# A change to a kernel

A Trainium2 kernel in raw Bass. Each change is traced through the code before it is run; then its result is given, and at the end why.

## The inputs

From the reference program:

~~~python
kernel_name = 'mk_audio_tower_d1_tok_aud1d768_r4_2fd6ad'
~~~

The reference program's inputs, by name, type and shape:

~~~text
x: float32 [64, 4000]
L0_tok_conv_w0: float32 [128, 1, 10]
L0_tok_ln_g0: float32 [128]
L0_tok_ln_b0: float32 [128]
L0_tok_conv_w1: float32 [128, 128, 3]
L0_tok_ln_g1: float32 [128]
L0_tok_ln_b1: float32 [128]
L0_tok_conv_w2: float32 [128, 128, 3]
L0_tok_ln_g2: float32 [128]
L0_tok_ln_b2: float32 [128]
L0_tok_conv_w3: float32 [128, 128, 3]
L0_tok_ln_g3: float32 [128]
L0_tok_ln_b3: float32 [128]
L0_tok_conv_w4: float32 [128, 128, 3]
L0_tok_ln_g4: float32 [128]
L0_tok_ln_b4: float32 [128]
L0_tok_conv_w5: float32 [128, 128, 2]
L0_tok_ln_g5: float32 [128]
L0_tok_ln_b5: float32 [128]
L0_tok_conv_w6: float32 [128, 128, 2]
L0_tok_ln_g6: float32 [128]
L0_tok_ln_b6: float32 [128]
L0_tok_fln_g: float32 [128]
L0_tok_fln_b: float32 [128]
L0_tok_proj_w: float32 [128, 192]
L0_tok_proj_b: float32 [192]
L0_attn_Wq: float32 [192, 192]
L0_attn_bq: float32 [192]
L0_attn_Wk: float32 [192, 192]
L0_attn_bk: float32 [192]
L0_attn_Wv: float32 [192, 192]
L0_attn_bv: float32 [192]
L0_attn_Wo: float32 [192, 192]
L0_attn_bo: float32 [192]
L0_ffn_router_w: float32 [192, 8]
L0_ffn_w_gate: float32 [8, 192, 192]
L0_ffn_w_up: float32 [8, 192, 192]
L0_ffn_w_down: float32 [8, 192, 192]
L0_ffn_ws_gate: float32 [192, 768]
L0_ffn_ws_up: float32 [192, 768]
L0_ffn_ws_down: float32 [768, 192]
L0_ffn_sg_w: float32 [192, 1]
L0_ffn_sg_b: float32 [1]
~~~

## The kernel

This version passes the check below. Parts that the changes do not touch are left out, as marked.

~~~python
from contextlib import ExitStack
from typing import NamedTuple
import concourse.bass as bass
import numpy as np
from concourse import mybir
F32 = mybir.dt.float32
BF16 = mybir.dt.bfloat16
ALU = mybir.AluOpType
ACT = mybir.ActivationFunctionType
AX = mybir.AxisListType
P = 128
CLIPS, SAMPLES, FRAMES = 64, 4000, 12
TAPS0, STRIDE0 = 10, 5
HALF_START = 1920
HALF_SAMPLES = 2005
CHUNK = 20
CHUNK_SAMPLES = STRIDE0 * (CHUNK - 1) + TAPS0
CHUNK_STEP = STRIDE0 * CHUNK
ITERS = 10
RING0, RING1, STEP2 = 40, 20, 10
BATCH_T = 8
TAPS = {1: 3, 2: 3, 3: 3, 4: 3, 5: 2, 6: 2}
TILES = {3: 49, 4: 24, 5: 12, 6: 6}
BLOCK0 = {1: 0, 2: 3, 3: 6, 4: 9, 5: 12, 6: 14}
BLOCKS, EARLY_BLOCKS = 16, 6
EPS = 1e-5
E, HEADS, HD = 192, 12, 16
TOK = CLIPS * FRAMES
TT, NT = 96, 8
FT, NF = 128, 6
HALF = TOK // 2
EXPERTS = 8
HC, ROUTED_HC = 18, 12
SLOTS = [(1, 0, 4, 0), (2, 4, 4, 1), (1, 4, 4, 0), (2, 8, 2, 1),
         (1, 8, 4, 0), (1, 12, 4, 0), (2, 0, 4, 0), (1, 16, 4, 0)]
NS = len(SLOTS)
C1_SLOT = [0, 2, 4, 5, 7]
C2_FIRST, C2_MID, C2_LAST = 6, 1, 3
BANK = [0, 1, 2, 0, 1, 2, 0, 1]
BANK_USED = [2, 2, 5, 3, 3, 3, 3, 3]
BATCH = {0: 1, 2: 2, 3: 3, 5: 4, 6: 5}
FIRST_SLOTS = [s for s in range(NS) if SLOTS[s][3] == 0]
CH_STAGE, CH_TURN, CH_COPY, CH_GRAM, CH_QUAD, CH_SPLIT = (
    {0: 2, 3: 3}, {1: 2, 4: 3}, {2: 2, 5: 3}, {2: 2, 5: 3}, {3: 2, 6: 3}, {4: 2, 7: 3})
SPLIT_STEPS = 5
CONSTS = 5
TOK_CONSTS = 3
ATT_LOADS = 14
QKV_GROUPS = 16
CHUNK_ORDER = list(range(ROUTED_HC, HC)) + list(range(ROUTED_HC))
DOWN_BLOCKS = ROUTED_HC // 3 * 4 + HC - ROUTED_HC
DOWN = [(list(range(ROUTED_HC, HC)), list(range(DOWN_BLOCKS - (HC - ROUTED_HC), DOWN_BLOCKS)), 2 * (HC - ROUTED_HC))]
# ... lines 53 to 55 left out
def ffn_order():
    out, down = [], 0
    for v in range(2 * HC):
        out.append(("hidden", v))
        if down < len(DOWN) and DOWN[down][2] + 1 <= v:
            out.append(("down", down))
            down += 1
    return out + [("down", d) for d in range(down, len(DOWN))]
FFN_ORDER = ffn_order()
def number(i, s):
    if isinstance(i, int) and i == 0:
        return FIRST_SLOTS.index(s)
    return i * NS + (s - (NS - len(FIRST_SLOTS)))
# ... lines 69 to 81 left out
def group(i, s):
    first = isinstance(i, int) and i == 0
    if first and s not in FIRST_SLOTS:
        return None
    layer, t0, tiles, back = SLOTS[s]
    n = number(i, s)
    used = n - BANK_USED[s]
    if first:
        same = [number(0, z) for z in FIRST_SLOTS if z < s and BANK[z] == BANK[s]]
        used = same[-1] if same else None
    par = n % 2 if first else s % 2
    if layer == 1:
        q = t0 // 4
        inputs = [(2 * t - 2) % RING0 for t in range(t0, t0 + 4)]
        if q == 4:
            free = (number(i, C2_FIRST),)
        elif first:
            free = ()
        else:
            free = (number_before(i, C2_FIRST) if q == 0 else number(i, C2_MID if q < 3 else C2_LAST),)
        return Group(n, 1, inputs, RING0, t0, tiles, BANK[s], par, (), used, free, 5 * i + q + 1)
    inputs = [(2 * m - 1) % RING1 for m in range(t0, t0 + tiles)]
    q = (2 * (t0 + tiles - 1) + 1) // 4
    fed = number(i, C1_SLOT[q]) if back == 0 else number_before(i, C1_SLOT[q])
    return Group(n, 2, inputs, RING1, (i - back) * STEP2 + t0, tiles, BANK[s], par, (fed,), used, (), None)
def number_before(i, s):
    if isinstance(i, int):
        return number(i - 1, s)
    return i * NS + (s - (NS - len(FIRST_SLOTS)) - NS)
BEFORE_TAIL = len(FIRST_SLOTS) + NS * (ITERS - 1)
def tail():
# ... lines 113 to 121 left out
    order = []
    while todo:
        best = None
        for k, (layer, t, tiles) in enumerate(todo):
# ... lines 126 to 138 left out
        _, k, need = best
        layer, t, tiles = todo.pop(k)
        n = BEFORE_TAIL + len(order)
        base = STEP2 * (ITERS - 1) if layer == 2 else 0
        if layer == 2:
            inputs = [(2 * m - 1) % RING1 for m in range(t, t + tiles)]
        else:
            inputs = [2 * m + (layer == 3) for m in range(t, t + tiles)]
        order.append(Group(n, layer, inputs, RING1 if layer == 2 else 0, base + t, tiles,
                           (2 + len(order)) % 3, n % 2, (need,), n - 3, (), None))
        for m in range(tiles):
            made[layer, base + t + m] = n
    return order
TAIL = tail()
GROUPS = BEFORE_TAIL + len(TAIL)
def back(i, s, d):
    if isinstance(i, int) and i == 0:
        at = FIRST_SLOTS.index(s) - d
        return group(0, FIRST_SLOTS[at]) if at >= 0 else None
    z = (s - d) % NS
    if z <= s:
        return group(i, z)
    if isinstance(i, int):
        return group(i - 1, z)
    g = group(i, z)
    less = lambda v: None if v is None else v - NS
    return g._replace(n=number_before(i, z), fed=tuple(map(less, g.fed)), bank_free=less(g.bank_free),
                      out_free=tuple(map(less, g.out_free)),
                      out=g.out - STEP2 if g.layer == 2 else g.out)
def audio_tower(nc: bass.Bass, x, conv_w, w0_rows, pick_term, shift, columns, ident, ident_b, proj, proj_b, wq, wk, wv, wo,
                router, gate, up, down, clip_rows, clip_mask, head_rows, rank, out):
    with ExitStack() as ctx:
        def sb(name, shape, dt=F32):
            return ctx.enter_context(nc.sbuf_tensor(name, shape, dt))
        def sem(name):
            return ctx.enter_context(nc.semaphore(name))
# ... lines 175 to 179 left out
        w0 = sb("w0", [P, P])
# ... lines 181 to 185 left out
        w0T = sb("w0T", [P, TAPS0])
        gram = sb("gram", [TAPS0, TAPS0])
        shift_sb = sb("shift_sb", [TAPS0, 2 * CHUNK_STEP])
        gband = sb("gband", [CHUNK_SAMPLES, CHUNK * TAPS0])
        col = sb("col", [P, 16])
        id_f = sb("id_f", [P, P])
        id_b = sb("id_b", [P, P], BF16)
        neg_half, eps = sb("neg_half", [P, CHUNK]), sb("eps", [P, 4])
        stage = sb("stage", [P, 2, CHUNK_SAMPLES])
        stageT = sb("stageT", [CHUNK_SAMPLES, P])
        quad = sb("quad", [P, CHUNK, TAPS0])
        var0 = sb("var0", [P, CHUNK])
        vare0 = sb("vare0", [P, CHUNK])
        rstd0 = sb("rstd0", [P, CHUNK])
# ... lines 200 to 203 left out
        sq = sb("sq", [P, 2, 512])
# ... lines 205 to 237 left out
        heads_out = sb("heads_out", [TT, E])
        logits = sb("logits", [P, NF, EXPERTS + 1])
        prob, key, first, second, gates = (sb(n, [P, NF, EXPERTS]) for n in ("prob", "key", "first", "second", "gates"))
        small = sb("small", [P, 8, NF])
        silu = sq[:, :, 0:HALF]
        ps = ctx.enter_context(nc.psum_tensor("ps", [P, 8, 512], F32))
        prod = [ps[:, b, :] for b in range(3)]
        turn = ps[:, 3, :]
        c0_ps = ps[:, 4:6, :]
        term_ps = ps[:, 6, :].bitcast(BF16)
        chunk_ps = ps[:, 7, :]
        x_in, w0_in, cw_in, cw2_in, col_in = (sem(n) for n in ("x_in", "w0_in", "cw_in", "cw2_in", "col_in"))
        consts = sem("consts")
        w0_step = sem("w0_step")
        w0_turned, gram_made, gband_made, gband_ready = (
            sem(n) for n in ("w0_turned", "gram_made", "gband_made", "gband_ready"))
        cmean_step, cw_ready = sem("cmean_step"), sem("cw_ready")
        staged, stage_turned, stage_copied, gram_x = (
            sem(n) for n in ("staged", "stage_turned", "stage_copied", "gram_x"))
        quad_made, var0_made, vare0_made, rstd0_made, split_step = (
            sem(n) for n in ("quad_made", "var0_made", "vare0_made", "rstd0_made", "split_step"))
        terms_turned, terms_copied, conv0_done, act0_done = (
            sem(n) for n in ("terms_turned", "terms_copied", "conv0_done", "act0_done"))
        conv_done, sq_done, var_done, rstd_step, rstd_done, norm_done, turned, act_done = (
            sem(n) for n in ("conv_done", "sq_done", "var_done", "rstd_step", "rstd_done", "norm_done",
                             "turned", "act_done"))
# ... lines 264 to 282 left out
        def window(c):
            s = stage[:, c, :]
            return bass.AP(tensor=s.tensor, offset=s.offset, ap=[list(s.ap[0]), [STRIDE0, CHUNK], [1, TAPS0]])
        def tiles(buf, first, n):
            return buf[:, bass.ds(first * P, n * P)] if not isinstance(first, int) else buf[:, first * P:(first + n) * P]
        def wait(eng, s, value):
            if not isinstance(value, int) or value > 0:
                eng.wait_ge(s, value)
        def qkv_copy(g, copy):
            b = (4 + g) % 8
            if g < 12:
                dst, t = (qT if g < 6 else kT), g % 2
                return copy(dst[:, (g % 6) // 2, HALF * t:HALF * t + HALF], ps[:, b, 0:HALF])
            return copy(vext[:, 2 * (g - 12):2 * (g - 12) + 2, :, 0:HD],
                        ps[0:TT, b, 0:2 * E].rearrange("p (a h d) -> p a h d", h=HEADS, d=HD))
        moved = nc.dram_tensor("moved", (TOK, E), F32).ap()
# ... lines 299 to 332 left out
        def _(pe):
            def chunk_turn(c, par):
                pe.wait_ge(staged, c + 1)
                wait(pe, quad_made, c)
                nc.tensor.transpose(chunk_ps[0:CHUNK_SAMPLES, 0:P], stage[:, par, :], id_f[:, :]).then_inc(stage_turned, 1)
            def chunk_gram(c):
                pe.wait_ge(stage_copied, c + 1)
                nc.tensor.matmul(chunk_ps[:, P:P + CHUNK * TAPS0], stageT[:, :], gband[:, :],
                                 start=True, stop=True).then_inc(gram_x, 1)
            def batch_turn(b, m, chunks):
                pe.wait_ge(split_step, SPLIT_STEPS * chunks)
                wait(pe, terms_copied, m)
                t0 = BATCH_T * (b % 5)
                for k in range(BATCH_T // 2):
                    last = nc.tensor.transpose(term_ps[:, P * k:P * k + P],
                                               terms[:, t0 + 2 * k:t0 + 2 * k + 2, :].rearrange("p t k -> p (t k)"), id_b[:, :])
                last.then_inc(terms_turned, 1)
            def batch_multiply(m):
                pe.wait_ge(terms_copied, m + 1)
                wait(pe, act0_done, m)
                nc.tensor.matmul(c0_ps[:, 0, :], w0_stack[0:64, :], termsT[0:64, :], start=True, stop=True)
                nc.tensor.matmul(c0_ps[:, 1, :], w0_stack[64:128, :], termsT[64:128, :],
                                 start=True, stop=True).then_inc(conv0_done, 1)
            def multiply(g):
                if g.batch is not None:
                    pe.wait_ge(act0_done, g.batch)
                for n in g.fed:
                    pe.wait_ge(act_done, n + 1)
                if g.bank_free is not None:
                    pe.wait_ge(norm_done, g.bank_free + 1)
                src, taps = acts[g.layer - 1], TAPS[g.layer]
                for t, first in enumerate(g.inputs):
                    for k in range(taps):
                        at = (first + k) % g.wrap if g.wrap else first + k
                        last = nc.tensor.matmul(prod[g.bank][:, P * t:P * t + P], src[:, P * at:P * at + P],
                                                cw[:, BLOCK0[g.layer] + k, :], start=(k == 0), stop=(k == taps - 1))
                last.then_inc(conv_done, 1)
            def turn_group(g):
                pe.wait_ge(norm_done, g.n + 1)
                wait(pe, act_done, g.n)
                for t in range(g.tiles):
                    last = nc.tensor.transpose(turn[:, P * t:P * t + P], yn[:, g.par, P * t:P * t + P], id_f[:, :])
                last.then_inc(turned, 1)
            def step(i, s, last):
                m = 5 * i + BATCH[s] if s in BATCH and not (last and BATCH[s] == 5) else None
                if m is not None:
                    b = BATCH[s]
                    batch_turn(b, m, 2 * i + (1 if b < 2 else 2 if b < 5 else 3))
                g = group(i, s)
                if g is not None:
                    multiply(g)
                    g2 = back(i, s, 2)
                    if g2 is not None:
                        turn_group(g2)
                if m is not None:
                    batch_multiply(m)
                if not last:
                    if s in CH_TURN:
                        chunk_turn(2 * i + CH_TURN[s], CH_TURN[s] % 2)
                    if s in CH_GRAM:
                        chunk_gram(2 * i + CH_GRAM[s])
            pe.wait_ge(w0_in, 5 * 16)
            pe.wait_ge(w0_step, 3)
            nc.tensor.transpose(chunk_ps[:, 0:TAPS0], w0[0:TAPS0, :], id_f[0:TAPS0, 0:TAPS0]).then_inc(w0_turned, 1)
            pe.wait_ge(gram_made, 1)
            nc.tensor.matmul(chunk_ps[0:TAPS0, 32:32 + TAPS0], w0T[:, :], w0T[:, :], start=True, stop=True).then_inc(w0_turned, 1)
            pe.wait_ge(gram_made, 2)
            for t in range(CHUNK):
                at = CHUNK_STEP - STRIDE0 - STRIDE0 * t
                last = nc.tensor.matmul(chunk_ps[0:CHUNK_SAMPLES, P + TAPS0 * t:P + TAPS0 * t + TAPS0],
                                        shift_sb[:, at:at + CHUNK_SAMPLES], gram[:, :], start=True, stop=True)
            last.then_inc(gband_made, 1)
            pe.wait_ge(gband_ready, 1)
            for c in range(2):
                chunk_turn(c, c)
                chunk_gram(c)
            pe.wait_ge(w0_step, W0_SPLIT)
            batch_turn(0, 0, 1)
            batch_multiply(0)
            pe.wait_ge(consts, CONSTS)
            pe.wait_ge(cw_ready, 1)
            for s in range(NS):
                step(0, s, False)
            with pe.Fori(1, ITERS - 1) as i:
                for s in range(NS):
                    step(i, s, False)
            for s in range(NS):
# ... lines 420 to 454 left out
            def turn_tokens(which):
                for t in range(2):
                    pe.wait_ge(ln_norm, NT * which + 4 * (t + 1))
                    for a in range(4 * t, 4 * t + 4):
                        at = TT * (a % 4)
                        nc.tensor.transpose(ps[:, t, at:at + TT], y[:, a, 0:P], id_f[0:TT, 0:TT])
                        last = nc.tensor.transpose(ps[0:E - P, 2 + t, at:at + TT], y[:, a, P:E], id_f[0:TT, 0:TT])
                    last.then_inc(ln_turned, 1)
# ... lines 463 to 487 left out
            for step_a in range(NT + 3):
                a = step_a
                if a < NT:
                    wait(pe, shifted, a)
                    tok = slice(TT * a, TT * a + TT)
                    for c in range(3):
# ... lines 494 to 498 left out
                if 0 <= a < NT:
                    pe.wait_ge(exp_done, a + 1)
                    wait(pe, att_copied, a)
                    for h in range(HEADS):
                        last = nc.tensor.transpose(ps[0:TT, 4 + h // 4, TT * (h % 4):TT * (h % 4) + TT],
# ... lines 504 to 506 left out
                if 0 <= a < NT:
                    pe.wait_ge(heads_done, a + 1)
                    nc.tensor.transpose(ps[:, 7, 256:256 + TT], heads_out[:, 0:P], id_f[0:TT, 0:TT])
                    nc.tensor.transpose(ps[0:E - P, 7, 256 + TT:256 + 2 * TT], heads_out[:, P:E],
                                        id_f[0:TT, 0:TT]).then_inc(heads_turned, 1)
                a = step_a - 2
                if 0 <= a < NT:
                    pe.wait_ge(att_copied, a + 1)
                    wait(pe, heads_copied, 2 * a)
                    for h in range(HEADS):
                        head = 4 * (h % 3) + h // 3
# ... lines 518 to 538 left out
            def hidden_units(v):
                c, t = CHUNK_ORDER[v // 2], v % 2
                wait(pe, hid_ready, v - 1)
                tok = slice(HALF * t, HALF * t + HALF)
                for k, w in enumerate((wg_sb, wu_sb)):
                    o = ps[:, 2 * (v % 2) + k, 0:HALF]
                    nc.tensor.matmul(o, w[0][:, P * c:P * c + P], yT_a[:, tok], start=True, stop=False)
                    last = nc.tensor.matmul(o, w[1][:, P * c:P * c + P], yT_b[:, tok], start=False, stop=True)
                last.then_inc(hid_done, 1)
            def down_products(d):
                chunks, blocks, need = DOWN[d]
                pe.wait_ge(hid_ready, need)
                for f in range(NF):
                    if f % 2 == 0:
# ... lines 553 to 565 left out
        def _(act):
            def square(g):
                act.wait_ge(conv_done, g.n + 1)
                wait(act, var_done, g.n - 1)
                nc.scalar.activation(sq[:, g.par, 0:g.tiles * P], prod[g.bank][:, 0:g.tiles * P], ACT.Square,
                                     scale=P ** -0.5).then_inc(sq_done, 1)
            def gelu(g):
                act.wait_ge(turned, g.n + 1)
                for n in g.out_free:
                    act.wait_ge(conv_done, n + 1)
                nc.scalar.activation(tiles(acts[g.layer], g.out, g.tiles), turn[:, 0:g.tiles * P], ACT.Gelu,
                                     bias=col[:, 8 + g.layer:9 + g.layer], scale=col[:, g.layer:g.layer + 1]).then_inc(act_done, 1)
            def gelu0(b, m, free):
                act.wait_ge(conv0_done, m + 1)
                if free is not None:
                    act.wait_ge(conv_done, free + 1)
                t0 = BATCH_T * (b % 5)
                ring = early[:, t0 * P:(t0 + BATCH_T) * P].rearrange("p (k two l) -> p two k l", two=2, l=P)
                nc.scalar.activation(ring, c0_ps[:, :, :].rearrange("p two (k l) -> p two k l", l=P), ACT.Gelu,
                                     bias=col[:, 8:9], scale=col[:, 0:1]).then_inc(act0_done, 1)
            def step(i, s, last):
                g = group(i, s)
                if g is not None and (g1 := back(i, s, 1)) is not None:
                    square(g1)
                z = s - 1
                if z in BATCH and not (last and BATCH[z] == 5):
                    b = BATCH[z]
                    if b == 5:
                        free = number(i, C1_SLOT[1])
                    elif b == 4:
                        free = number(i, C1_SLOT[0])
                    else:
                        free = None if isinstance(i, int) and i == 0 else number_before(i, C1_SLOT[b + 1])
                    gelu0(b, 5 * i + b, free)
                if g is not None and (g3 := back(i, s, 3)) is not None:
                    gelu(g3)
# ... lines 602 to 636 left out
            def copy_tokens(which):
                for t in range(2):
                    act.wait_ge(ln_turned, 2 * which + t + 1)
                    nc.scalar.activation(yT_a[:, HALF * t:HALF * t + HALF], ps[:, t, 0:HALF], ACT.Copy).then_inc(yTa_ready, 1)
# ... lines 641 to 644 left out
            for step_a in range(NT + 3):
# ... lines 646 to 656 left out
                if 0 <= a < NT:
                    act.wait_ge(att_turned, a + 1)
                    wait(act, values_done, a)
                    nc.scalar.activation(attT[:, :, :].rearrange("p (b h) k -> p b (h k)", b=3), ps[0:TT, 4:7, 0:4 * TT],
                                         ACT.Copy).then_inc(att_copied, 1)
# ... lines 662 to 665 left out
            for v in range(2 * HC):
                act.wait_ge(hid_done, v + 1)
                wait(act, hid_ready, v - 1)
                nc.scalar.activation(silu[:, v % 2, :], ps[:, 2 * (v % 2), 0:HALF], ACT.Silu).then_inc(silu_done, 1)
        @block.gpsimd
        def _(pool):
            def stage_chunk(c, par):
                wait(pool, split_step, SPLIT_STEPS * (c - 2) + 1)
                pool.tensor_copy(stage[:, par, :], x_sb[:, bass.ds(c * CHUNK_STEP, CHUNK_SAMPLES)]
                                 if not isinstance(c, int) else x_sb[:, c * CHUNK_STEP:c * CHUNK_STEP + CHUNK_SAMPLES]).then_inc(staged, 1)
            def rstd_chunk(c):
                pool.wait_ge(vare0_made, c + 1)
                wait(pool, split_step, SPLIT_STEPS * (c - 1) + 1)
                pool.tensor_tensor(rstd0[:, :], vare0[:, :], neg_half[:, :], ALU.pow).then_inc(rstd0_made, 1)
            def rstd_group(g):
                pool.wait_ge(var_done, g.n + 1)
                t = g.tiles
                pool.tensor_tensor(vare[:, g.par, 0:t], var[:, g.par, 0:t], eps[:, 0:t], ALU.add).then_inc(rstd_step, 1)
                pool.wait_ge(rstd_step, g.n + 1)
                wait(pool, norm_done, g.n - 1)
                pool.tensor_tensor(rstd[:, g.par, 0:t], vare[:, g.par, 0:t], neg_half[:, 0:t], ALU.pow).then_inc(rstd_done, 1)
            def step(i, s, last):
                if group(i, s) is not None and (g1 := back(i, s, 1)) is not None:
                    rstd_group(g1)
                if not last:
                    if s in CH_STAGE:
                        stage_chunk(2 * i + CH_STAGE[s], CH_STAGE[s] % 2)
                    if s in CH_QUAD:
                        rstd_chunk(2 * i + CH_QUAD[s])
            pool.memset(neg_half[:, :], -0.5).then_inc(consts, 1)
            pool.memset(eps[:, :], EPS).then_inc(consts, 1)
            pool.memset(terms[:, :, :], 0.0).then_inc(consts, 1)
            pool.memset(early[:, (RING0 - 2) * P:RING0 * P], 0.0).then_inc(consts, 1)
            pool.memset(x1[:, (RING1 - 1) * P:RING1 * P], 0.0).then_inc(consts, 1)
            pool.wait_ge(x_in, 32)
            pool.wait_ge(consts, CONSTS)
            stage_chunk(0, 0)
            stage_chunk(1, 1)
            rstd_chunk(0)
            rstd_chunk(1)
            for s in range(NS):
                step(0, s, False)
            with pool.Fori(1, ITERS - 1) as i:
                for s in range(NS):
                    step(i, s, False)
            for s in range(NS):
                step(ITERS - 1, s, True)
            for g in [group(ITERS - 1, NS - 1)] + TAIL:
                rstd_group(g)
            pool.wait_ge(act_done, GROUPS)
            pool.memset(ones[:, :], 1.0).then_inc(tok_consts, 1)
            pool.memset(yT_b[64:65, :], 1.0).then_inc(tok_consts, 1)
            pool.wait_ge(tok_consts, 2)
            pool.memset(vext, 1.0).then_inc(tok_consts, 1)
            def rstd_tokens(k, sem_in, at, rows, n):
                pool.wait_ge(sem_in, at)
                pool.tensor_scalar(vtok[0:rows, 0:n], mv[0:rows, 0:n, 1], 1.0, EPS, ALU.mult, ALU.add).then_inc(tok_var, 1)
                pool.wait_ge(tok_var, k + 1)
                pool.tensor_tensor(rtok[0:rows, 0:n], vtok[0:rows, 0:n], neg_half[0:rows, 0:n], ALU.pow).then_inc(tok_rstd, 1)
            rstd_tokens(0, fln_stats, 2, P, 6)
            rstd_tokens(1, ln_stats, 2, TT, NT)
            rstd_tokens(2, ln_stats, 4, TT, NT)
        @block.vector
        def _(dve):
            def copy_terms(m):
                dve.wait_ge(terms_turned, m + 1)
                wait(dve, conv0_done, m)
                nc.vector.tensor_copy(termsT[:, :], term_ps[:, 0:512]).then_inc(terms_copied, 1)
            def copy_stage(c):
                dve.wait_ge(stage_turned, c + 1)
                wait(dve, gram_x, c)
                nc.vector.tensor_copy(stageT[:, :], chunk_ps[0:CHUNK_SAMPLES, 0:P]).then_inc(stage_copied, 1)
            def quad_chunk(c, par):
                dve.wait_ge(gram_x, c + 1)
                wait(dve, vare0_made, c)
                nc.vector.tensor_tensor(quad[:, :, :], chunk_ps[:, P:P + CHUNK * TAPS0].rearrange("p (t k) -> p t k", k=TAPS0),
                                        window(par), ALU.mult).then_inc(quad_made, 1)
                dve.wait_ge(quad_made, c + 1)
                nc.vector.tensor_reduce(var0[:, :], quad[:, :, :], AX.X, ALU.add).then_inc(var0_made, 1)
                dve.wait_ge(var0_made, c + 1)
                wait(dve, rstd0_made, c)
                nc.vector.tensor_scalar(vare0[:, :], var0[:, :], 0.0, EPS, ALU.max, ALU.add).then_inc(vare0_made, 1)
            def split_chunk(c, par, used):
                dve.wait_ge(rstd0_made, c + 1)
                k = SPLIT_STEPS * c
                wait(dve, split_step, k)
                nc.vector.tensor_tensor(xs[:, :, :], window(par), rstd0[:, :].unsqueeze(2).to_broadcast([P, CHUNK, TAPS0]),
                                        ALU.mult).then_inc(split_step, 1)
                dve.wait_ge(split_step, k + 1)
                if used is not None:
                    dve.wait_ge(terms_turned, used)
                t = terms[:, CHUNK * par:CHUNK * par + CHUNK, :]
                def section(a, n):
                    return t[:, :, TAPS0 * a:TAPS0 * (a + n)].rearrange("p t (s k) -> p t s k", k=TAPS0)
                def again(v, n):
                    return v[:, :, :].unsqueeze(2).to_broadcast([P, CHUNK, n, TAPS0])
                nc.vector.tensor_copy(section(0, 3), again(xs, 3)).then_inc(split_step, 1)
                dve.wait_ge(split_step, k + 2)
                nc.vector.tensor_tensor(xrest[:, :, :], xs[:, :, :], t[:, :, 0:TAPS0], ALU.subtract).then_inc(split_step, 1)
                dve.wait_ge(split_step, k + 3)
                nc.vector.tensor_copy(section(3, 2), again(xrest, 2)).then_inc(split_step, 1)
                dve.wait_ge(split_step, k + 4)
                nc.vector.tensor_tensor(t[:, :, 5 * TAPS0:6 * TAPS0], xrest[:, :, :], t[:, :, 3 * TAPS0:4 * TAPS0],
                                        ALU.subtract).then_inc(split_step, 1)
            def sum_group(g):
                dve.wait_ge(sq_done, g.n + 1)
                wait(dve, rstd_step, g.n - 1)
                nc.vector.tensor_reduce(var[:, g.par, 0:g.tiles], sq[:, g.par, 0:g.tiles * P].rearrange("p (t c) -> p t c", c=P),
                                        AX.X, ALU.add).then_inc(var_done, 1)
            def norm_group(g):
                dve.wait_ge(rstd_done, g.n + 1)
                wait(dve, turned, g.n - 1)
                t = g.tiles
                nc.vector.tensor_tensor(yn[:, g.par, 0:t * P].rearrange("p (t c) -> p t c", c=P),
                                        prod[g.bank][:, 0:t * P].rearrange("p (t c) -> p t c", c=P),
                                        rstd[:, g.par, 0:t].unsqueeze(2).to_broadcast([P, t, P]), ALU.mult).then_inc(norm_done, 1)
            def step(i, s, last):
                if s in BATCH and not (last and BATCH[s] == 5):
                    copy_terms(5 * i + BATCH[s])
                g = group(i, s)
                g1 = back(i, s, 1) if g is not None else None
                if g1 is not None:
                    sum_group(g1)
                if not last:
                    if s in CH_COPY:
                        copy_stage(2 * i + CH_COPY[s])
                    if s in CH_QUAD:
                        quad_chunk(2 * i + CH_QUAD[s], CH_QUAD[s] % 2)
                if g1 is not None:
                    norm_group(g1)
                if not last and s in CH_SPLIT:
                    c = CH_SPLIT[s]
                    split_chunk(2 * i + c, c % 2, 5 * i + (3 if c == 2 else 5))
            dve.wait_ge(w0_in, 5 * 16)
            done = [0]
            def w0_next(ins):
                done[0] += 1
                ins.then_inc(w0_step, 1)
                dve.wait_ge(w0_step, done[0])
            w0_next(nc.vector.tensor_reduce(w0mean[:, :], w0[:, :], AX.X, ALU.add))
            w0_next(nc.vector.tensor_scalar(w0mean[:, :], w0mean[:, :], -1.0 / P, None, ALU.mult))
            w0_next(nc.vector.tensor_scalar(w0[:, :], w0[:, :], w0mean[:, 0:1], None, ALU.add))
            dve.wait_ge(w0_turned, 1)
            nc.vector.tensor_copy(w0T[:, :], chunk_ps[:, 0:TAPS0]).then_inc(gram_made, 1)
            dve.wait_ge(w0_turned, 2)
            nc.vector.tensor_scalar(gram[:, :], chunk_ps[0:TAPS0, 32:32 + TAPS0], 1.0 / P, None, ALU.mult).then_inc(gram_made, 1)
            dve.wait_ge(gband_made, 1)
            nc.vector.tensor_copy(gband[:, :], chunk_ps[0:CHUNK_SAMPLES, P:P + CHUNK * TAPS0]).then_inc(gband_ready, 1)
            w0_next(nc.vector.tensor_copy(w0term[:, 0, :], w0[:, :]))
            w0_next(nc.vector.tensor_tensor(w0rest[:, :], w0[:, :], w0term[:, 0, :], ALU.subtract))
            w0_next(nc.vector.tensor_copy(w0term[:, 1, :], w0rest[:, :]))
            w0_next(nc.vector.tensor_tensor(w0term[:, 2, :], w0rest[:, :], w0term[:, 1, :], ALU.subtract))
            w0_next(nc.vector.tensor_scalar(w0_stack[:, :], w0term[:, 0, :], pick_sb[:, 0:1], None, ALU.mult))
            for k in (1, 2):
                w0_next(nc.vector.scalar_tensor_tensor(w0_stack[:, :], w0term[:, k, :], pick_sb[:, k:k + 1], w0_stack[:, :],
                                                       ALU.mult, ALU.add))
            assert done[0] == W0_SPLIT
            copy_stage(0)
            quad_chunk(0, 0)
            copy_stage(1)
            quad_chunk(1, 1)
            dve.wait_ge(consts, CONSTS)
            split_chunk(0, 0, None)
            split_chunk(1, 1, None)
            copy_terms(0)
            def centre(a, b, base):
                nc.vector.tensor_reduce(cmean[:, a:b], cw[:, a:b, :], AX.X, ALU.add).then_inc(cmean_step, 1)
                dve.wait_ge(cmean_step, base + 1)
                nc.vector.tensor_scalar(cmean[:, a:b], cmean[:, a:b], -1.0 / P, None, ALU.mult).then_inc(cmean_step, 1)
                dve.wait_ge(cmean_step, base + 2)
                for k in range(a, b):
                    last = nc.vector.tensor_scalar(cw[:, k, :], cw[:, k, :], cmean[:, k:k + 1], None, ALU.add)
                last.then_inc(cw_ready, 1)
# ... lines 839 to 843 left out
            centre(EARLY_BLOCKS, BLOCKS, 2)
            with dve.Fori(1, ITERS - 1) as i:
                for s in range(NS):
                    step(i, s, False)
            for s in range(NS):
                step(ITERS - 1, s, True)
            for g in [group(ITERS - 1, NS - 1)] + TAIL:
                sum_group(g)
                norm_group(g)
            for j in range(6):
                if j in (0, 4):
                    dve.wait_ge(fln_turned, 1 + j // 4)
                last = nc.vector.bn_stats(stat[:, j, :], ps[:, j // 4, P * (j % 4):P * (j % 4) + P])
            last.then_inc(fln_stats, 1)
            dve.wait_ge(fln_stats, 1)
# ... lines 859 to 867 left out
            def norm_tokens(which, h, ready):
# ... lines 869 to 878 left out
                for a in range(NT):
                    nc.vector.tensor_scalar(y[:, a, :], h[:, a, :], mv[0:TT, a, 0:1], rtok[0:TT, a:a + 1],
                                            ALU.subtract, ALU.mult).then_inc(ln_norm, 1)
                for t in range(2):
                    dve.wait_ge(ln_turned, 2 * which + t + 1)
# ... lines 884 to 889 left out
            for step_a in range(NT + 2):
                a = step_a
                if a < NT:
                    dve.wait_ge(scores_done, a + 1)
                    s4 = ps[0:TT, 0:4, 0:3 * TT].rearrange("p r (c k) -> p r c k", k=TT)
                    t4 = top[:, :].rearrange("p (r c) -> p r c", c=3)
                    wait(dve, shifted, a)
                    nc.vector.tensor_reduce(t4, s4, AX.X, ALU.max).then_inc(top_done, 1)
                    dve.wait_ge(top_done, a + 1)
                    wait(dve, att_turned, a - 1)
                    nc.vector.tensor_tensor(att[:, a % 2, :, :].rearrange("p (r c) k -> p r c k", c=3), s4,
                                            t4.unsqueeze(3).to_broadcast([TT, 4, 3, TT]), ALU.subtract).then_inc(shifted, 1)
                a = step_a - 2
                if 0 <= a < NT:
                    dve.wait_ge(values_done, a + 1)
                    o = ps[0:TT, 7, 0:HEADS * (HD + 1)].rearrange("p (h d) -> p h d", d=HD + 1)
                    wait(dve, heads_done, a)
                    nc.vector.reciprocal(rsum[:, :], o[:, :, HD]).then_inc(rsum_done, 1)
                    dve.wait_ge(rsum_done, a + 1)
                    wait(dve, heads_turned, a)
                    nc.vector.tensor_tensor(heads_out[:, :].rearrange("p (c r d) -> p r c d", r=4, d=HD),
                                            o[:, :, 0:HD].rearrange("p (r c) d -> p r c d", c=3),
                                            rsum[:, :].rearrange("p (r c) -> p r c", c=3).unsqueeze(3).to_broadcast([TT, 4, 3, HD]),
                                            ALU.mult).then_inc(heads_done, 1)
            for k in range(NT // 2):
                dve.wait_ge(out_done, k + 1)
# ... lines 916 to 919 left out
            def router_next(ins):
                steps[0] += 1
                ins.then_inc(router_step, 1)
                dve.wait_ge(router_step, steps[0])
            def wide(v):
                return v.unsqueeze(2).to_broadcast([P, NF, EXPERTS])
# ... lines 926 to 949 left out
            def gate_units(v):
                c, t = CHUNK_ORDER[v // 2], v % 2
                dve.wait_ge(silu_done, v + 1)
                nc.vector.tensor_tensor(hidden[:, c, HALF * t:HALF * t + HALF], ps[:, 2 * (v % 2) + 1, 0:HALF], silu[:, v % 2, :],
                                        ALU.mult).then_inc(hid_ready, 1)
            def add_down(d):
                for f in range(NF):
                    if f % 2 == 0:
                        dve.wait_ge(down_done, NF // 2 * d + f // 2 + 1)
                    if d == 0:
                        dve.wait_ge(h2_moved, 32)
                        weight = small[:, 1, f:f + 1]
                    else:
                        dve.wait_ge(acc_done, NF * (d - 1) + f + 1)
                        weight = gates[:, f, d - 1:d]
                    nc.vector.scalar_tensor_tensor(acc[:, f, :], ps[:, 4 + f // 2, E * (f % 2):E * (f % 2) + E], weight, acc[:, f, :],
                                                   ALU.mult, ALU.add).then_inc(acc_done, 1)
            for kind, k in FFN_ORDER:
                (gate_units if kind == "hidden" else add_down)(k)
def layout(a):
    f, b16 = np.float32, mybir.dt.np(BF16)
    w0 = a["L0_tok_conv_w0"][:, 0, :].T
# ... lines 972 to 980 left out
    def with_bias(w, bias):
        return np.concatenate([w, bias[None, :]])
    def by_head(w):
        out = np.zeros((w.shape[0], HEADS, 32), f)
        out[:, :, 0:HD] = w.reshape(w.shape[0], HEADS, HD)
        return out.reshape(w.shape[0], HEADS * 32)
    def beside(w, shared):
        w = np.concatenate([w.transpose(1, 0, 2).reshape(E, EXPERTS * E), shared], axis=1)
        return np.concatenate([w, np.zeros((1, w.shape[1]), f)])
# ... lines 990 to 1000 left out
    same = clip[None, :] == np.arange(8)[:, None]
# ... lines 1002 to 1004 left out
    return {
# ... lines 1006 to 1021 left out
        "rank": np.tile(np.arange(EXPERTS, 0, -1, dtype=f), (P, NF)),
    }
def kernel(**inputs):
    import concourse.bacc as bacc
    from concourse.bass_utils import run_bass_kernel_spmd as run
    arrays = {k: np.ascontiguousarray(v) for k, v in layout({k: np.asarray(v) for k, v in inputs.items()}).items()}
    nc = bacc.Bacc("TRN2", target_bir_lowering=False, num_devices=1)
    ins = {k: nc.dram_tensor(f"in_{k}", v.shape, mybir.dt.from_np(v.dtype), kind="ExternalInput").ap()
           for k, v in arrays.items()}
    out = nc.dram_tensor("out", (TOK, E), F32, kind="ExternalOutput").ap()
    audio_tower(nc, **ins, out=out)
    r = run(nc, [{f"in_{k}": v for k, v in arrays.items()}], core_ids=[0])
    return r.results[0]["out"].reshape(CLIPS, FRAMES, E)
~~~

## The check

Each version is built for the chip and then run in the instruction-level simulator with its race detector on. The run must end, and the outputs must be finite and agree with the reference within bounds. A version can fail by a data race, a semaphore race, a deadlock, NaN or inf, wrong values, a read of memory that it has not written, or a refusal by the build. The simulator fills memory that was never written with NaN and refuses most reads of bytes that still belong to an earlier tile.

## Change 1, to the kernel above

~~~diff
--- before.py
+++ after.py
@@ -36,12 +36,11 @@
 NS = len(SLOTS)
 C1_SLOT = [0, 2, 4, 5, 7]
 C2_FIRST, C2_MID, C2_LAST = 6, 1, 3
-BANK = [0, 1, 2, 0, 1, 2, 0, 1]
-BANK_USED = [2, 2, 5, 3, 3, 3, 3, 3]
+BANKS = 4
 BATCH = {0: 1, 2: 2, 3: 3, 5: 4, 6: 5}
 FIRST_SLOTS = [s for s in range(NS) if SLOTS[s][3] == 0]
-CH_STAGE, CH_TURN, CH_COPY, CH_GRAM, CH_QUAD, CH_SPLIT = (
-    {0: 2, 3: 3}, {1: 2, 4: 3}, {2: 2, 5: 3}, {2: 2, 5: 3}, {3: 2, 6: 3}, {4: 2, 7: 3})
+CH_STAGE, CH_GRAM, CH_QUAD, CH_SPLIT = {0: 2, 3: 3}, {1: 2, 4: 3}, {2: 2, 5: 3}, {4: 2, 7: 3}
+CH_RSTD = {2: (2, 0), 3: (2, 1), 5: (3, 0), 6: (3, 1)}
 SPLIT_STEPS = 5
 CONSTS = 5
 TOK_CONSTS = 3
@@ -85,11 +84,10 @@
         return None
     layer, t0, tiles, back = SLOTS[s]
     n = number(i, s)
-    used = n - BANK_USED[s]
+    used = n - BANKS
     if first:
-        same = [number(0, z) for z in FIRST_SLOTS if z < s and BANK[z] == BANK[s]]
-        used = same[-1] if same else None
-    par = n % 2 if first else s % 2
+        used = n - BANKS if n >= BANKS else None
+    par, bank = (s + len(FIRST_SLOTS)) % 2, (s + len(FIRST_SLOTS)) % BANKS
     if layer == 1:
         q = t0 // 4
         inputs = [(2 * t - 2) % RING0 for t in range(t0, t0 + 4)]
@@ -99,11 +97,11 @@
             free = ()
         else:
             free = (number_before(i, C2_FIRST) if q == 0 else number(i, C2_MID if q < 3 else C2_LAST),)
-        return Group(n, 1, inputs, RING0, t0, tiles, BANK[s], par, (), used, free, 5 * i + q + 1)
+        return Group(n, 1, inputs, RING0, t0, tiles, bank, par, (), used, free, 5 * i + q + 1)
     inputs = [(2 * m - 1) % RING1 for m in range(t0, t0 + tiles)]
     q = (2 * (t0 + tiles - 1) + 1) // 4
     fed = number(i, C1_SLOT[q]) if back == 0 else number_before(i, C1_SLOT[q])
-    return Group(n, 2, inputs, RING1, (i - back) * STEP2 + t0, tiles, BANK[s], par, (fed,), used, (), None)
+    return Group(n, 2, inputs, RING1, (i - back) * STEP2 + t0, tiles, bank, par, (fed,), used, (), None)
 def number_before(i, s):
     if isinstance(i, int):
         return number(i - 1, s)
@@ -145,7 +143,7 @@
         else:
             inputs = [2 * m + (layer == 3) for m in range(t, t + tiles)]
         order.append(Group(n, layer, inputs, RING1 if layer == 2 else 0, base + t, tiles,
-                           (2 + len(order)) % 3, n % 2, (need,), n - 3, (), None))
+                           n % BANKS, n % 2, (need,), n - BANKS, (), None))
         for m in range(tiles):
             made[layer, base + t + m] = n
     return order
@@ -241,11 +239,12 @@
         small = sb("small", [P, 8, NF])
         silu = sq[:, :, 0:HALF]
         ps = ctx.enter_context(nc.psum_tensor("ps", [P, 8, 512], F32))
-        prod = [ps[:, b, :] for b in range(3)]
-        turn = ps[:, 3, :]
-        c0_ps = ps[:, 4:6, :]
-        term_ps = ps[:, 6, :].bitcast(BF16)
-        chunk_ps = ps[:, 7, :]
+        prod = [ps[:, b, :] for b in range(BANKS)]
+        turn = ps[:, 4, :]
+        c0_ps = ps[:, 5:7, :]
+        chunk_ps = ps[:, 7, 0:CHUNK * TAPS0]
+        term_ps = ps[:, 7, :].bitcast(BF16)[:, 512:]
+        setup_ps = ps[:, 7, :]
         x_in, w0_in, cw_in, cw2_in, col_in = (sem(n) for n in ("x_in", "w0_in", "cw_in", "cw2_in", "col_in"))
         consts = sem("consts")
         w0_step = sem("w0_step")
@@ -337,10 +336,11 @@
                 nc.tensor.transpose(chunk_ps[0:CHUNK_SAMPLES, 0:P], stage[:, par, :], id_f[:, :]).then_inc(stage_turned, 1)
             def chunk_gram(c):
                 pe.wait_ge(stage_copied, c + 1)
-                nc.tensor.matmul(chunk_ps[:, P:P + CHUNK * TAPS0], stageT[:, :], gband[:, :],
+                nc.tensor.matmul(chunk_ps[:, :], stageT[:, :], gband[:, :],
                                  start=True, stop=True).then_inc(gram_x, 1)
-            def batch_turn(b, m, chunks):
+            def batch_turn(b, m, chunks, read):
                 pe.wait_ge(split_step, SPLIT_STEPS * chunks)
+                pe.wait_ge(quad_made, read)
                 wait(pe, terms_copied, m)
                 t0 = BATCH_T * (b % 5)
                 for k in range(BATCH_T // 2):
@@ -353,7 +353,7 @@
                 nc.tensor.matmul(c0_ps[:, 0, :], w0_stack[0:64, :], termsT[0:64, :], start=True, stop=True)
                 nc.tensor.matmul(c0_ps[:, 1, :], w0_stack[64:128, :], termsT[64:128, :],
                                  start=True, stop=True).then_inc(conv0_done, 1)
-            def multiply(g):
+            def multiply(g, between=None):
                 if g.batch is not None:
                     pe.wait_ge(act0_done, g.batch)
                 for n in g.fed:
@@ -362,6 +362,8 @@
                     pe.wait_ge(norm_done, g.bank_free + 1)
                 src, taps = acts[g.layer - 1], TAPS[g.layer]
                 for t, first in enumerate(g.inputs):
+                    if between is not None and t == g.tiles // 2:
+                        batch_turn(*between)
                     for k in range(taps):
                         at = (first + k) % g.wrap if g.wrap else first + k
                         last = nc.tensor.matmul(prod[g.bank][:, P * t:P * t + P], src[:, P * at:P * at + P],
@@ -375,31 +377,35 @@
                 last.then_inc(turned, 1)
             def step(i, s, last):
                 m = 5 * i + BATCH[s] if s in BATCH and not (last and BATCH[s] == 5) else None
+                between = None
                 if m is not None:
                     b = BATCH[s]
-                    batch_turn(b, m, 2 * i + (1 if b < 2 else 2 if b < 5 else 3))
+                    read = 2 if last else 2 + sum(z < s for z in CH_GRAM)
+                    between = (b, m, 2 * i + (1 if b < 2 else 2 if b < 5 else 3), 2 * i + read)
                 g = group(i, s)
+                if g is None and m is not None:
+                    batch_turn(*between)
                 if g is not None:
-                    multiply(g)
+                    multiply(g, between)
                     g2 = back(i, s, 2)
                     if g2 is not None:
                         turn_group(g2)
                 if m is not None:
                     batch_multiply(m)
                 if not last:
-                    if s in CH_TURN:
-                        chunk_turn(2 * i + CH_TURN[s], CH_TURN[s] % 2)
+                    if s in CH_STAGE:
+                        chunk_turn(2 * i + CH_STAGE[s], CH_STAGE[s] % 2)
                     if s in CH_GRAM:
                         chunk_gram(2 * i + CH_GRAM[s])
             pe.wait_ge(w0_in, 5 * 16)
             pe.wait_ge(w0_step, 3)
-            nc.tensor.transpose(chunk_ps[:, 0:TAPS0], w0[0:TAPS0, :], id_f[0:TAPS0, 0:TAPS0]).then_inc(w0_turned, 1)
+            nc.tensor.transpose(setup_ps[:, 0:TAPS0], w0[0:TAPS0, :], id_f[0:TAPS0, 0:TAPS0]).then_inc(w0_turned, 1)
             pe.wait_ge(gram_made, 1)
-            nc.tensor.matmul(chunk_ps[0:TAPS0, 32:32 + TAPS0], w0T[:, :], w0T[:, :], start=True, stop=True).then_inc(w0_turned, 1)
+            nc.tensor.matmul(setup_ps[0:TAPS0, 32:32 + TAPS0], w0T[:, :], w0T[:, :], start=True, stop=True).then_inc(w0_turned, 1)
             pe.wait_ge(gram_made, 2)
             for t in range(CHUNK):
                 at = CHUNK_STEP - STRIDE0 - STRIDE0 * t
-                last = nc.tensor.matmul(chunk_ps[0:CHUNK_SAMPLES, P + TAPS0 * t:P + TAPS0 * t + TAPS0],
+                last = nc.tensor.matmul(setup_ps[0:CHUNK_SAMPLES, P + TAPS0 * t:P + TAPS0 * t + TAPS0],
                                         shift_sb[:, at:at + CHUNK_SAMPLES], gram[:, :], start=True, stop=True)
             last.then_inc(gband_made, 1)
             pe.wait_ge(gband_ready, 1)
@@ -407,7 +413,7 @@
                 chunk_turn(c, c)
                 chunk_gram(c)
             pe.wait_ge(w0_step, W0_SPLIT)
-            batch_turn(0, 0, 1)
+            batch_turn(0, 0, 1, 2)
             batch_multiply(0)
             pe.wait_ge(consts, CONSTS)
             pe.wait_ge(cw_ready, 1)
@@ -673,10 +679,11 @@
                 wait(pool, split_step, SPLIT_STEPS * (c - 2) + 1)
                 pool.tensor_copy(stage[:, par, :], x_sb[:, bass.ds(c * CHUNK_STEP, CHUNK_SAMPLES)]
                                  if not isinstance(c, int) else x_sb[:, c * CHUNK_STEP:c * CHUNK_STEP + CHUNK_SAMPLES]).then_inc(staged, 1)
-            def rstd_chunk(c):
+            def rstd_chunk(c, half):
                 pool.wait_ge(vare0_made, c + 1)
                 wait(pool, split_step, SPLIT_STEPS * (c - 1) + 1)
-                pool.tensor_tensor(rstd0[:, :], vare0[:, :], neg_half[:, :], ALU.pow).then_inc(rstd0_made, 1)
+                v = slice(CHUNK // 2 * half, CHUNK // 2 * (half + 1))
+                pool.tensor_tensor(rstd0[:, v], vare0[:, v], neg_half[:, v], ALU.pow).then_inc(rstd0_made, 1)
             def rstd_group(g):
                 pool.wait_ge(var_done, g.n + 1)
                 t = g.tiles
@@ -690,8 +697,8 @@
                 if not last:
                     if s in CH_STAGE:
                         stage_chunk(2 * i + CH_STAGE[s], CH_STAGE[s] % 2)
-                    if s in CH_QUAD:
-                        rstd_chunk(2 * i + CH_QUAD[s])
+                    if s in CH_RSTD:
+                        rstd_chunk(2 * i + CH_RSTD[s][0], CH_RSTD[s][1])
             pool.memset(neg_half[:, :], -0.5).then_inc(consts, 1)
             pool.memset(eps[:, :], EPS).then_inc(consts, 1)
             pool.memset(terms[:, :, :], 0.0).then_inc(consts, 1)
@@ -701,8 +708,9 @@
             pool.wait_ge(consts, CONSTS)
             stage_chunk(0, 0)
             stage_chunk(1, 1)
-            rstd_chunk(0)
-            rstd_chunk(1)
+            for c in range(2):
+                for half in range(2):
+                    rstd_chunk(c, half)
             for s in range(NS):
                 step(0, s, False)
             with pool.Fori(1, ITERS - 1) as i:
@@ -738,15 +746,16 @@
             def quad_chunk(c, par):
                 dve.wait_ge(gram_x, c + 1)
                 wait(dve, vare0_made, c)
-                nc.vector.tensor_tensor(quad[:, :, :], chunk_ps[:, P:P + CHUNK * TAPS0].rearrange("p (t k) -> p t k", k=TAPS0),
+                nc.vector.tensor_tensor(quad[:, :, :], chunk_ps[:, :].rearrange("p (t k) -> p t k", k=TAPS0),
                                         window(par), ALU.mult).then_inc(quad_made, 1)
+            def var_chunk(c):
                 dve.wait_ge(quad_made, c + 1)
                 nc.vector.tensor_reduce(var0[:, :], quad[:, :, :], AX.X, ALU.add).then_inc(var0_made, 1)
                 dve.wait_ge(var0_made, c + 1)
-                wait(dve, rstd0_made, c)
+                wait(dve, rstd0_made, 2 * c)
                 nc.vector.tensor_scalar(vare0[:, :], var0[:, :], 0.0, EPS, ALU.max, ALU.add).then_inc(vare0_made, 1)
             def split_chunk(c, par, used):
-                dve.wait_ge(rstd0_made, c + 1)
+                dve.wait_ge(rstd0_made, 2 * c + 2)
                 k = SPLIT_STEPS * c
                 wait(dve, split_step, k)
                 nc.vector.tensor_tensor(xs[:, :, :], window(par), rstd0[:, :].unsqueeze(2).to_broadcast([P, CHUNK, TAPS0]),
@@ -780,22 +789,23 @@
                                         prod[g.bank][:, 0:t * P].rearrange("p (t c) -> p t c", c=P),
                                         rstd[:, g.par, 0:t].unsqueeze(2).to_broadcast([P, t, P]), ALU.mult).then_inc(norm_done, 1)
             def step(i, s, last):
+                if not last and s in CH_GRAM:
+                    copy_stage(2 * i + CH_GRAM[s])
+                if not last and s in CH_QUAD:
+                    quad_chunk(2 * i + CH_QUAD[s], CH_QUAD[s] % 2)
+                g = group(i, s)
+                if g is not None and (g2 := back(i, s, 2)) is not None:
+                    norm_group(g2)
                 if s in BATCH and not (last and BATCH[s] == 5):
                     copy_terms(5 * i + BATCH[s])
-                g = group(i, s)
-                g1 = back(i, s, 1) if g is not None else None
-                if g1 is not None:
+                if g is not None and (g1 := back(i, s, 1)) is not None:
                     sum_group(g1)
                 if not last:
-                    if s in CH_COPY:
-                        copy_stage(2 * i + CH_COPY[s])
                     if s in CH_QUAD:
-                        quad_chunk(2 * i + CH_QUAD[s], CH_QUAD[s] % 2)
-                if g1 is not None:
-                    norm_group(g1)
-                if not last and s in CH_SPLIT:
-                    c = CH_SPLIT[s]
-                    split_chunk(2 * i + c, c % 2, 5 * i + (3 if c == 2 else 5))
+                        var_chunk(2 * i + CH_QUAD[s])
+                    if s in CH_SPLIT:
+                        c = CH_SPLIT[s]
+                        split_chunk(2 * i + c, c % 2, 5 * i + (3 if c == 2 else 5))
             dve.wait_ge(w0_in, 5 * 16)
             done = [0]
             def w0_next(ins):
@@ -806,11 +816,11 @@
             w0_next(nc.vector.tensor_scalar(w0mean[:, :], w0mean[:, :], -1.0 / P, None, ALU.mult))
             w0_next(nc.vector.tensor_scalar(w0[:, :], w0[:, :], w0mean[:, 0:1], None, ALU.add))
             dve.wait_ge(w0_turned, 1)
-            nc.vector.tensor_copy(w0T[:, :], chunk_ps[:, 0:TAPS0]).then_inc(gram_made, 1)
+            nc.vector.tensor_copy(w0T[:, :], setup_ps[:, 0:TAPS0]).then_inc(gram_made, 1)
             dve.wait_ge(w0_turned, 2)
-            nc.vector.tensor_scalar(gram[:, :], chunk_ps[0:TAPS0, 32:32 + TAPS0], 1.0 / P, None, ALU.mult).then_inc(gram_made, 1)
+            nc.vector.tensor_scalar(gram[:, :], setup_ps[0:TAPS0, 32:32 + TAPS0], 1.0 / P, None, ALU.mult).then_inc(gram_made, 1)
             dve.wait_ge(gband_made, 1)
-            nc.vector.tensor_copy(gband[:, :], chunk_ps[0:CHUNK_SAMPLES, P:P + CHUNK * TAPS0]).then_inc(gband_ready, 1)
+            nc.vector.tensor_copy(gband[:, :], setup_ps[0:CHUNK_SAMPLES, P:P + CHUNK * TAPS0]).then_inc(gband_ready, 1)
             w0_next(nc.vector.tensor_copy(w0term[:, 0, :], w0[:, :]))
             w0_next(nc.vector.tensor_tensor(w0rest[:, :], w0[:, :], w0term[:, 0, :], ALU.subtract))
             w0_next(nc.vector.tensor_copy(w0term[:, 1, :], w0rest[:, :]))
@@ -820,10 +830,10 @@
                 w0_next(nc.vector.scalar_tensor_tensor(w0_stack[:, :], w0term[:, k, :], pick_sb[:, k:k + 1], w0_stack[:, :],
                                                        ALU.mult, ALU.add))
             assert done[0] == W0_SPLIT
-            copy_stage(0)
-            quad_chunk(0, 0)
-            copy_stage(1)
-            quad_chunk(1, 1)
+            for c in range(2):
+                copy_stage(c)
+                quad_chunk(c, c)
+                var_chunk(c)
             dve.wait_ge(consts, CONSTS)
             split_chunk(0, 0, None)
             split_chunk(1, 1, None)
@@ -847,9 +857,15 @@
                     step(i, s, False)
             for s in range(NS):
                 step(ITERS - 1, s, True)
-            for g in [group(ITERS - 1, NS - 1)] + TAIL:
-                sum_group(g)
-                norm_group(g)
+            every = [group(ITERS - 1, NS - 2), group(ITERS - 1, NS - 1)] + TAIL
+            normed = 0
+            for k, g in enumerate(every):
+                after = max(every[k + 1].fed) if 1 <= k + 1 < len(every) and every[k + 1].fed else 0
+                if k > 0:
+                    sum_group(g)
+                while normed <= k and (normed < k or after >= g.n - 2 or g is every[-1]):
+                    norm_group(every[normed])
+                    normed += 1
             for j in range(6):
                 if j in (0, 4):
                     dve.wait_ge(fln_turned, 1 + j // 4)
~~~

### Trace

1. Hunks in diff order.
- Constants: `BANK`/`BANK_USED` become `BANKS = 4`. The chunk schedule becomes `CH_GRAM = {1: 2, 4: 3}` and `CH_QUAD = {2: 2, 5: 3}`, with a new `CH_RSTD`.
- `group`: `used` is n-4, and `par, bank` come from `s + len(FIRST_SLOTS)`. `tail` takes `n % BANKS` and `n - BANKS`.
- PSUM: prod banks 0-3, turn 4, c0 5-6, and bank 7 shared by `chunk_ps`, `term_ps` and `setup_ps`.
- PE: `batch_turn` gains a `quad_made` wait and moves inside `multiply`. `chunk_turn` is issued at the `CH_STAGE` slots.
- Pool: `rstd_chunk` is split into halves, two `rstd0_made` increments per chunk.
- Vector: `quad_chunk` is split from `var_chunk`. `norm_group` moves to two slots back. The drain after the last step has its own order.

2. Bank 7 layout. `chunk_ps` is fp32 columns 0..199, bytes 0..799. `term_ps` starts at bf16 element 512, byte 1024, and its 512 elements end at byte 2048. The bytes are disjoint, but the bank is one, so PE writes against Vector reads must be ordered. The Trainium skill (PSUM) says two engines on one bank and quadrant at once raise a collision, even at different columns.

3. Is bank 7 ordered in trip 0? At s=0, `read` = 2 and the set-up has made quads 0 and 1. PE then does `chunk_turn(2)`, and at s=1 `chunk_gram(2)` waits for `stage_copied` 3. At s=2 `read` = 2 + 1 = 3, so `batch_turn(2)` follows Vector's `quad_chunk(2)`. `batch_multiply(m)` waits for `terms_copied`, which keeps the later chunk writes behind `copy_terms`. At s=3 `read` is 3, and at s=5 and s=6 it is 4. In the last trip `read` is 2, so the value is 20, exactly the 20 chunks. These close by `pe.wait_ge(quad_made, read)` and `pe.wait_ge(terms_copied, m + 1)`.

4. Can these waits form a cycle? Vector at s=2 starts with `quad_chunk(2)`, which needs `gram_x` 3; PE gives that at s=1, before its s=2 batch. Vector then reaches `copy_terms(2)`, which needs the s=2 `batch_turn`, which needs `quad_made` 3, already made. At s=1 PE's gram needs `stage_copied` 3, and Vector's s=1 starts with that copy. No cycle there.

5. The halves of rstd0. `var_chunk(1)` waits for `rstd0_made` 2, both halves of chunk 0. `rstd_chunk(1, half)` waits for `split_step` 1, from `split_chunk(0)`, which waits for `rstd0_made` 2 and not for chunk 1. In the loop chunk 2's halves are at slots 2 and 3 and its split at 4; chunk 3's are at 5 and 6 with the split at 7. The counts agree.

6. Banks and parity in a middle trip. For i >= 1, `n = 8i + s - 2`, and `(s + 6) % 4` equals `n % 4`; parity is likewise `n % 2`. Then `used = n - 4` names the previous user of the bank. The printed tail expressions continue the same rule.

7. Does that hold in trip 0? `FIRST_SLOTS` is [0, 2, 4, 5, 6, 7], and `number(0, s)` is its index, so n is not s-2. Worked out:
- s=0: n=0, bank 2, par 0
- s=2: n=1, bank 0, par 0
- s=4: n=2, bank 2, par 0
- s=5: n=3, bank 3, par 1
- s=6: n=4, bank 0, par 0
- s=7: n=5, bank 1, par 1

The removed text used `n % 2 if first` for parity, and looked for an earlier slot with the same bank for `used`. The new `used = n - BANKS if n >= BANKS else None` gives None for n=2, although n=0 already holds bank 2.

8. Does another wait order multiply n=2 after the last read of n=0? That read is Vector's `norm_group(n=0)`, which reads `prod[2]`. `back(0, s, 2)` first reaches n=0 at s=4, so it is in Vector's step 4. PE at s=4 calls `multiply(n=2)` first and only then `turn_group(n=0)`, whose `norm_done` wait comes too late. The waits in that multiply are `g.batch` = 5*0+2+1 = 3, giving `act0_done` 3; `fed` is empty and `bank_free` is None.

9. Indirect order through `act0_done` 3: it is `gelu0(2, ...)` on Scalar at s=3, needing `conv0_done` 3, in turn `terms_copied` 3, Vector step 2. PE step 3 adds `batch_multiply(3)` with `terms_copied` 4, from Vector step 3, and `chunk_turn(3)` with `staged` 4 and `quad_made` 3. `staged` 4 follows Pool's step 2, whose `rstd_group(n=0)` needs only `var_done` 1. Every one of these precedes Vector's step 4; none needs `norm_done` 1. So the start=True matmuls of n=2 overwrite bank 2 with nothing ordering them after the norm's read of n=0. The square of n=0 is safe, since Vector's step 2 sums it before `copy_terms(3)`. The norm is not.

10. Same parity error on SBUF. Groups 0, 1 and 2 all use par 0. `wait(act, var_done, g.n - 1)` for n=1 is a wait for 0, skipped, so `square(n=1)` may write `sq[:, 0]` while `sum_group(n=0)` reads it: Vector's step 2 puts `copy_terms(2)` before that sum, and `gelu0(2)` only needs the former. `norm_group(n=1)` has `wait(dve, turned, 0)`, also skipped, yet writes `yn[:, 0]`, which `turn_group(n=0)` reads on PE at s=4. For n=1 these are further unordered pairs.

11. Does n=4 on bank 0 add another? Its `used` is 0, while bank 0 was last n=1's. PE at s=5 ran `turn_group(n=1)`, which waits for `norm_done` 2, so that pair is ordered by chance. Bank 2 at n=6 names `used` 2, which is right.

12. Remaining places: the split `multiply` interleaves writes to bank 7 with accumulation in banks 0-3, so no first-matmul clear reaches an open sum. In the drain, the first `every` entry is only normed, its sum having been made in step 7. Lines of `tail` are partly left out, so its dependencies are not judged.

13. Weighing: the reworked bank 7 and the chunk schedule close. The first trip does not, because slot numbers are used where group numbers are needed. No cycle was found to stop the run earlier. The unordered pairs are on `sq` and `yn` at par 0 and on PSUM bank 2 (PE's n=2 against Vector's norm of n=0), all in the first trip and independent of the data. The forecast is a data race reported by the detector, ahead of any comparison of values.

Verdict before the run: it fails with a data race (chance of passing: 3 in 100).

### Result

The version failed with a data race.

~~~text
RaceCondition: Single-core race (core 0)
WRITE(sq) without proper synchronization with prior op READ(sq) which is DVE instruction #45, but this WRITE is only synchronized with DVE instructions through #44.
Prior Instruction I-3186 : DVE TensorReduce wait:S[sq_done]>=1 out=[dt.float32@var_set:[[8, 128], [1, 4]]] in=[dt.float32@sq_set:[[1024, 128], [128, 4], [1, 128]]] op=AluOpType.add axis=AxisListType.X  update:S[var_done]++1
Current Instruction I-2150 : ACT Activation wait:S[conv_done]>=2 out=[dt.float32@sq_set:[[1024, 128], [1, 512]]] in=[dt.float32@ps_set:[[4096, 128], [1, 512]], 0, 0.08838834764831845, 0] func=ActivationFunctionType.Square  update:S[sq_done]++1
~~~

## Trying a fix

Step 10 found it: `conv_done` 2 marks the square of n=1, unordered with `sum_group(n=0)`, the read waiting for `sq_done` 1; both use par 0. Step 7's slot-derived `par, bank` is at fault. Trip 0 needs both from n, which also mends bank 2.

~~~diff
--- before.py
+++ after.py
@@ -88,5 +88,6 @@
     if first:
         used = n - BANKS if n >= BANKS else None
-    par, bank = (s + len(FIRST_SLOTS)) % 2, (s + len(FIRST_SLOTS)) % BANKS
+    turn_no = n if first else s + len(FIRST_SLOTS)
+    par, bank = turn_no % 2, turn_no % BANKS
     if layer == 1:
         q = t0 // 4
~~~

Trip 0 now gives n=0 to 5 banks 0, 1, 2, 3, 0, 1 and alternating parity, so `var_done`, `turned` and `used` waits name the true previous users. Slots 4 to 7 keep their values, and trip 1 starts at n=6 on bank 2. The patch adds no wait or instruction. The remaining risk is a fault hidden until now, chiefly in the drain, where the PE lines and part of `tail` are left out. Chance of passing: 87 in 100.

The patched version passed the check.

The run confirms that the patched version passes this check; it was not run on a chip. The patch cures the fault: group n=1 now has the other half of `sq` and `yn`, and n=0 and n=2 no longer share bank 2. It adds no wait and gives up no part of the change. The bank and the parity were mended in one run, so neither is proven alone, and the bank 2 fault was never reported by itself.

## Why change 1 failed

The rule comes from the code: `wait(act, var_done, g.n - 1)` lets a square run one group ahead of its sum, so consecutive groups must use different halves of `sq`. For n=1 the value is 0 and `wait` skips it. That is harmless when the halves alternate, since the wait is only meant to cover the group two back. The old kernel made them alternate with `n % 2 if first`.

A chip would be exposed too: the Trainium skill's overview calls unsynchronized concurrent access to the same memory a real hazard. No chip run is shown.

The trace in hindsight. Steps 7 and 10 decided it; step 10 names the reported pair.

One part of step 10 is false. "For n=1 these are further unordered pairs" includes the `yn` write of `norm_group(n=1)` against `turn_group(n=0)`. Vector's step 5 first runs `quad_chunk(3)`, which waits for `gram_x` 4. PE issues that gram at s=4 after `turn_group(n=0)`, and the Trainium skill's TensorE page says matmuls complete in program order. The open `yn` pair is `norm_group(n=2)` (wait `turned` 1) against `turn_group(n=1)`.

The bank 2 fault of steps 8 and 9 holds on the code but was not shown by a run, since the check stopped earlier.

To carry over. When buffer halves and banks are picked from a slot number while waits count group numbers, tabulate both for every trip, above all a shortened first one, where skipped slots can make them disagree, and check that each wait covers the last user of the half or bank.
